# A change to a kernel

A Trainium2 kernel in raw Bass for eight cores. Each change is traced through the code before it is run; then its result is given, and at the end why.

## The inputs

The reference program's inputs, by name, type and shape, before any split over the cores:

~~~text
x: float32 [32, 128, 128]
ctx_1024: float32 [32, 77, 128]
g_xattn: float32 [2]
g_ffn: float32 [2]
L0_xattn_Wq: float32 [128, 128]
L0_xattn_Wkv: float32 [128, 256]
L0_xattn_Wo: float32 [128, 128]
L0_xattn_bo: float32 [128]
L0_ffn_W_enc: float32 [128, 256]
L0_ffn_b_enc: float32 [256]
L0_ffn_W_s2c: float32 [256, 64]
L0_ffn_b_s2c: float32 [64]
L0_ffn_Wr: float32 [64, 8]
L0_ffn_br: float32 [8]
L0_ffn_W1: float32 [8, 64, 128]
L0_ffn_b1: float32 [8, 128]
L0_ffn_W2: float32 [8, 128, 64]
L0_ffn_b2: float32 [8, 64]
L0_ffn_W_c2s: float32 [64, 256]
L0_ffn_b_c2s: float32 [256]
L0_ffn_W_dec: float32 [256, 128]
L0_ffn_b_dec: float32 [128]
L0_ffn_ln_g: float32 [128]
L0_ffn_ln_b: float32 [128]
L1_xattn_Wq: float32 [128, 128]
L1_xattn_bq: float32 [128]
L1_xattn_Wk: float32 [128, 128]
L1_xattn_bk: float32 [128]
L1_xattn_Wv: float32 [128, 128]
L1_xattn_bv: float32 [128]
L1_ffn_Wg: float32 [8, 128]
L1_ffn_routing_bias: float32 [8]
L1_ffn_W1: float32 [8, 341, 128]
L1_ffn_W2: float32 [8, 341, 128]
L1_ffn_W3: float32 [8, 128, 341]
L1_ffn_Ws1: float32 [341, 128]
L1_ffn_Ws2: float32 [341, 128]
L1_ffn_Ws3: float32 [128, 341]
~~~

## The kernel

This version passes the check below. Parts that the changes do not touch are left out, as marked.

~~~python
from contextlib import ExitStack
import numpy as np
import concourse.bass as bass
from concourse import mybir
CORES = 8
BATCHES, T, S, D = 32, 128, 77, 128
B = BATCHES // CORES
NB = 2
G = B // NB
GT = NB * T
AT, AS = B * T, B * S
HEADS = 16
HD = D // HEADS
NQ = 4
QUADS = HEADS // NQ
QR = NQ * HD
# ... lines 17 to 46 left out
RING = 8
PARTS = 4
W3_ORDER = (PARTS - 1, *range(PARTS - 1))
SMALL = [("ws", at[0], at[1], to) for at, to in (
    ((0, 512), 0), ((512, 1024), 512), ((WS["c2s"][0], NS_COLS), WK["c2s"][0]))]
PIECES = SMALL + [(w, i * W1C // PARTS, (i + 1) * W1C // PARTS, i * W1C // PARTS) for w, order in (
    ("w1", range(PARTS)), ("w2", range(PARTS)), ("w3", W3_ORDER)) for i in order]
PIECE = max(b - a for _, a, b, _ in PIECES)
class Signal:
    def __init__(self, sem, per):
        self.sem, self.per = sem, per
    def upto(self, g, k=None):
        return g * self.per + (self.per if k is None else k)
class Norm:
    def __init__(self, signal, sb, name, groups, n, tile, *stages):
        self.n, self.tile = n, tile
# ... lines 63 to 69 stand in the diff
    def mean(self, g, t):
        return self.mv[:, g * self.n + t, 0:1]
    def inverse(self, g, t):
        return self.work[:, 2, g * self.n + t:g * self.n + t + 1]
    def vector_stat(self, nc, g, t):
        nc.vector.bn_stats(self.stats[:, g * self.n + t, :], self.tile(g, t)).then_inc(self.steps.sem, 1)
    def vector_moment(self, nc, dve, g, t):
        dve.wait_ge(self.steps.sem, self.steps.upto(g, t + 1))
        nc.vector.bn_aggr(self.mv[:, g * self.n + t, :], self.stats[:, g * self.n + t, :]).then_inc(self.steps.sem, 1)
    def vector_moments(self, nc, dve, g):
        for t in range(self.n):
            self.vector_stat(nc, g, t)
        for t in range(self.n):
            self.vector_moment(nc, dve, g, t)
    def pool_inverse(self, nc, pool, g, exponent):
        v, y = (self.work[:, k, g * self.n:(g + 1) * self.n] for k in (0, 2))
        pool.wait_ge(self.steps.sem, self.steps.upto(g, 2 * self.n))
        nc.gpsimd.tensor_scalar(v, self.mv[:, g * self.n:(g + 1) * self.n, 1], 1.0, EPS, ALU.mult, ALU.add)\
# ... lines 88 to 93 stand in the diff
            nc.vector.tensor_scalar(out[:, t, :], self.tile(g, t), self.mean(g, t), self.inverse(g, t),
                                    ALU.subtract, ALU.mult).then_inc(self.rows.sem, 1)
    def tensor_turn(self, nc, pe, g, bank, rows, ident):
        for t in range(self.n):
            pe.wait_ge(self.rows.sem, self.rows.upto(g, t + 1))
            last = nc.tensor.transpose(bank[:, t * D:(t + 1) * D], rows[:, t, :], ident)
        last.then_inc(self.turned.sem, 1)
    def scalar_full(self, nc, act, g, bank, out):
        act.wait_ge(self.turned.sem, self.turned.upto(g))
        nc.scalar.copy(out, bank[:, 0:self.n * T]).then_inc(self.full.sem, 1)
    def scalar_high(self, nc, act, g, bank, high):
        act.wait_ge(self.turned.sem, self.turned.upto(g))
        nc.scalar.copy(high, bank[:, 0:self.n * T]).then_inc(self.high.sem, 1)
    def vector_low(self, nc, dve, g, bank, high, low):
        dve.wait_ge(self.high.sem, self.high.upto(g))
        nc.vector.tensor_tensor(low, bank[:, 0:self.n * T], high.bitcast(F32), ALU.subtract).then_inc(self.low.sem, 1)
# ... lines 110 to 112 left out
def unfold_step(nc, dve, unfold, made, g, step, t, v):
# ... lines 114 to 118 left out
    if step == "halve":
        last = nc.vector.tensor_scalar(v, t, -0.5, 0.5, ALU.mult, ALU.add)
# ... lines 121 to 124 left out
    else:
        last = nc.vector.tensor_tensor(t, t, t, ALU.mult)
    last.then_inc(unfold.sem, 1)
class Router:
    def __init__(self, signal, sb, name, k, tri, ident, extra, by_tanh):
# ... lines 130 to 143 left out
        self.steps = signal(f"{name}_steps", 9)
# ... lines 145 to 148 left out
        self.turned = signal(f"{name}_turned", 1)
# ... lines 150 to 152 left out
    def vector_logits(self, nc, dve, g, bank, bias):
        if g:
            dve.wait_ge(self.steps.sem, self.steps.upto(g - 1))
            dve.wait_ge(self.ranks.sem, self.ranks.upto(g - 1))
        nc.vector.tensor_tensor(self.lg[:, :, :], bank[:, 0:NB * E0].rearrange("p (t e) -> p t e", e=E0),
                                bias.rearrange("p (o e) -> p o e", o=1).to_broadcast([T, NB, E0]), ALU.add)\
            .then_inc(self.logits.sem, 1)
    def vector_shift(self, nc, dve, g):
        own = self.lg.rearrange("p t (e o) -> p t e o", o=1).to_broadcast([T, NB, E0, E0])
        other = self.lg.rearrange("p t (o e) -> p t o e", o=1).to_broadcast([T, NB, E0, E0])
        dve.wait_ge(self.logits.sem, self.logits.upto(g))
        nc.vector.tensor_reduce(self.top[:, :], self.lg[:, :, :], AX.X, ALU.max).then_inc(self.steps.sem, 1)
        nc.vector.tensor_tensor(self.eq[:, :, :, :], other, own, ALU.is_equal).then_inc(self.compared.sem, 1)
        nc.vector.tensor_tensor(self.gr[:, :, :, :], other, own, ALU.is_gt).then_inc(self.compared.sem, 1)
        dve.wait_ge(self.steps.sem, self.steps.upto(g, 1))
        nc.vector.tensor_tensor(self.d[:, :, :], self.lg[:, :, :], self.wide(self.top), ALU.subtract)\
            .then_inc(self.steps.sem, 1)
    def scalar_exp(self, nc, act, g):
        act.wait_ge(self.steps.sem, self.steps.upto(g, 2))
        if self.by_tanh:
            nc.scalar.activation(self.ex[:, :, :], self.d[:, :, :], ACT.Tanh, scale=TANH_SCALE).then_inc(self.exp.sem, 1)
# ... lines 174 to 178 left out
    def vector_step(self, nc, dve, g, i):
        if i in UNFOLD_STEPS:
            unfold_step(nc, dve, self.unfold, self.exp, g, i, self.ex[:, :, :], self.d[:, :, :])
        elif i == 0:
# ... lines 183 to 185 left out
            nc.vector.tensor_tensor(eq, eq, tri, ALU.mult).then_inc(self.ranks.sem, 1)
# ... lines 187 to 190 left out
        elif i == 2:
            dve.wait_ge(self.ranks.sem, self.ranks.upto(g))
            nc.vector.tensor_reduce(self.rank[:, :, :], self.gr[:, :, :, :], AX.X, ALU.add).then_inc(self.steps.sem, 1)
        elif i == 3:
            dve.wait_ge(self.steps.sem, self.steps.upto(g, 3))
# ... lines 196 to 199 left out
            nc.vector.scalar_tensor_tensor(out=self.em[:, :, :], in0=self.rank[:, :, :], scalar=self.k - 0.5,
                                           in1=self.ex[:, :, :], op0=ALU.is_lt, op1=ALU.mult).then_inc(self.steps.sem, 1)
        elif i == 4:
            dve.wait_ge(self.steps.sem, self.steps.upto(g, 4))
            nc.vector.tensor_reduce(self.tot[:, :], self.em[:, :, :], AX.X, ALU.add).then_inc(self.steps.sem, 1)
        elif i == 5:
            dve.wait_ge(self.steps.sem, self.steps.upto(g, 5))
            nc.vector.reciprocal(self.tot[:, :], self.tot[:, :]).then_inc(self.steps.sem, 1)
        elif i == 6:
            dve.wait_ge(self.steps.sem, self.steps.upto(g, 6))
            if g:
                dve.wait_ge(self.turned.sem, self.turned.upto(g - 1))
            nc.vector.tensor_tensor(self.d[:, :, :], self.em[:, :, :], self.wide(self.tot), ALU.mult)\
                .then_inc(self.steps.sem, 1)
            nc.vector.tensor_tensor(self.parts[:, :, 0:E0].bitcast(F32R), self.em[:, :, :], self.wide(self.tot), ALU.mult)\
                .then_inc(self.steps.sem, 1)
        else:
            n = self.n
            dve.wait_ge(self.steps.sem, self.steps.upto(g, 8))
            nc.vector.tensor_tensor(self.parts[:, :, n:n + E0].bitcast(F32R), self.d[:, :, :], self.parts[:, :, 0:E0],
                                    ALU.subtract).then_inc(self.steps.sem, 1)
    def tensor_turn(self, nc, pe, g, bank):
        pe.wait_ge(self.steps.sem, self.steps.upto(g))
        for t in range(NB):
            last = nc.tensor.transpose(bank[:, t * T:(t + 1) * T], self.parts[:, t, :], self.ident)
        last.then_inc(self.turned.sem, 1)
    def scalar_keep(self, nc, act, g, bank, out):
        act.wait_ge(self.turned.sem, self.turned.upto(g))
# ... lines 228 to 237 left out
def build(nc, x_d, ctxt_d, gates_d, wa_d, rows_d, const_d, ws_d, wf_d, wl_d, sel0_d, sel1_d, w1_d, w2_d, w3_d, out_d):
    with ExitStack() as ctx:
        def sb(name, shape, dt=F32):
            return ctx.enter_context(nc.sbuf_tensor(name, shape, dt))
        def signal(name, per=1):
            return Signal(ctx.enter_context(nc.semaphore(name)), per)
# ... lines 244 to 264 left out
        def wcol(name, i=0, n=None, rows=128):
            a, b = WF[name]
            return wf[0:rows, a:b] if n is None else wf[0:rows, a + i * n:a + (i + 1) * n]
# ... lines 268 to 282 left out
        zeroed = signal("zeroed")
        exponent_set = signal("exponent_set")
        sel0_zeroed, parts_zeroed, sel1_zeroed, rows_zeroed = (
            signal("sel0_zeroed"), signal("parts_zeroed", 2), signal("sel1_zeroed"), signal("rows_zeroed", 2))
        idle_ready = signal("idle_ready")
        half_b = sb("half_b", [128, 4])
        gl = sb("gl", [128, 2, D])
        f_xn = sb("f_xn", [T, G, NB, D])
        f_xt = sb("f_xt", [D, G, GT])
        te, tm = sb("te", [128, 2, GT]), sb("tm", [128, 2, GT])
        half_w = sb("half_w", [128, 2 * 2 * M0 + 2 * D])
        ones = sb("ones", [128, 128])
        idle = sb("idle", [128, 512], BF16)
        c_bias, dec_row = sb("c_bias", [128, 1]), sb("dec_row", [128, D])
        c32 = sb("c32", [128, GT])
        cs = sb("cs", [128, G, GT], F32R)
# ... lines 299 to 305 stand in the diff
        halves, gl_ready = signal("halves", 2), signal("gl_ready")
        bias_made, bias_ready = signal("bias_made"), signal("bias_ready", 2)
        enc_made, enc_tanh = signal("enc_made"), signal("enc_tanh", 2)
        c_made, c_full, c_high, c_ready, l_made = (signal(n) for n in ("c_made", "c_full", "c_high", "c_ready", "l_made"))
        z_made, g_made, r_ready, hp_ready, y_made = (
            signal(n, E0) for n in ("z_made", "g_made", "r_ready", "hp_ready", "y_made"))
        ys_high, ys_ready, m_made, d_made = (signal(n) for n in ("ys_high", "ys_ready", "m_made", "d_made"))
        m_tanh, dn_ready, f_bias, f_done = signal("m_tanh", 2), signal("dn_ready", NB), signal("f_bias"), signal("f_done", NB)
        bqs, bvt = sb("bqs", [128, 1]), sb("bvt", [128, D])
        kt, v1 = sb("kt", [D, AS]), sb("v1", [S, AT])
# ... lines 316 to 322 stand in the diff
        small_ready = signal("small_ready", 4)
        k1_made, k1_ready, v1_made, v1_ready = (signal(n) for n in ("k1_made", "k1_ready", "v1_made", "v1_ready"))
        q1_made, q1_ready, s_made, s_top, ss1_ready, ex1_ready, ex1_tanh = (
            signal(n) for n in ("q1_made", "q1_ready", "s_made", "s_top", "ss1_ready", "ex1_ready", "ex1_tanh"))
        ex1_halved, ex1_inverse, ex1_unfold = (signal(n) for n in ("ex1_halved", "ex1_inverse", "ex1_unfold"))
        tot_steps, p_turned, pt_ready, o_made, a_bias = (
            signal("tot_steps", 3), signal("p_turned"), signal("pt_ready"), signal("o_made"), signal("a_bias"))
        a_done, l1_made = signal("a_done", NB), signal("l1_made")
        h1_made, h2_made, gate_made, si_ready, ab_ready, ag_ready, ah_ready, al_ready, down_made = (
            signal(n, CH) for n in ("h1_made", "h2_made", "gate_made", "si_ready", "ab_ready", "ag_ready", "ah_ready",
                                    "al_ready", "down_made"))
        al_last = signal("al_last")
        od_ready, od_turned, x_out, stored = signal("od_ready"), signal("od_turned"), signal("x_out"), signal("stored", 16)
        a0_norm = Norm(signal, sb, "a0_norm", 1, B, lambda g, t: x[:, t, :], "rows")
        x_turned, xt_ready = signal("x_turned"), signal("xt_ready")
        k_made, kcs, kf_ready, kb_ready = signal("k_made", 2), signal("kcs", 2), signal("kf_ready"), signal("kb_ready", NQ - 1)
# ... lines 339 to 366 left out
        with ExitStack() as l1:
# ... lines 368 to 372 left out
            a_xn, b_xn = sb1("a_xn", [T, NB, D]), sb1("b_xn", [T, NB, D])
# ... lines 374 to 417 left out
        with nc.Block() as block:
            @block.sync
            def _(sp_):
# ... lines 421 to 440 left out
                for g in range(G):
# ... lines 442 to 444 left out
                sp_.wait_ge(stored.sem, 16 * G)
            @block.gpsimd
            def _(pool):
# ... lines 448 to 457 left out
                def ffn_bias(g):
                    pool.wait_ge(gl_ready.sem, 1)
                    pool.wait_ge(f_norm.rows.sem, f_norm.rows.upto(g))
                    nc.gpsimd.tensor_tensor(xh_of(g), xh_of(g), gl[:, 1:2, :].to_broadcast([T, NB, D]), ALU.add)\
                        .then_inc(f_bias.sem, 1)
                def attention_bias(g):
                    pool.wait_ge(small_ready.sem, 4)
                    pool.wait_ge(a_norm.rows.sem, a_norm.rows.upto(g))
# ... lines 466 to 480 left out
                nc.gpsimd.memset(sel0[:, :].bitcast(F32), 0.0).then_inc(sel0_zeroed.sem, 1)
                nc.gpsimd.memset(router0.parts[:, :, :], 0.0).then_inc(parts_zeroed.sem, 1)
                nc.gpsimd.memset(router1.parts[:, :, :], 0.0).then_inc(parts_zeroed.sem, 1)
                pool.wait_ge(sel0_zeroed.sem, 1)
                nc.gpsimd.dma_start(sel0[0:2 * E0, :], sel0_d.bitcast(F32R)).then_inc(sel0_in.sem, 16)
                pool.wait_ge(zeroed.sem, 3)
                nc.gpsimd.memset(vx[:, :, :, HD:HD + 1], 1.0).then_inc(zeroed.sem, 1)
                pool.wait_ge(exponent_set.sem, 1)
                a0_norm.pool_inverse(nc, pool, 0, exponent)
                pool.wait_ge(zeroed.sem, 4)
                pool.wait_ge(v_part.sem, 2)
                nc.gpsimd.tensor_tensor(vx_parts[:, :, :, 2, 0:HD], vr1.rearrange(heads, b=B, h=HEADS),
                                        vx_parts[:, :, :, 1, 0:HD], ALU.subtract).then_inc(v_third.sem, 1)
                pool.wait_ge(v_third.sem, 1)
                for u in range(UNITS):
# ... lines 496 to 504 stand in the diff
                        nc.gpsimd.memset(sel1[:, :].bitcast(F32), 0.0).then_inc(sel1_zeroed.sem, 1)
                ffn_bias(0)
                after_attention0(pool)
                pool.wait_ge(sel1_zeroed.sem, 1)
                nc.gpsimd.dma_start(sel1[0:2 * (E1 + 1), :], sel1_d.bitcast(F32R)).then_inc(sel1_in.sem, 16)
                piece_low_(small)
                ffn_bias(1)
                for i in range(small + 1, small + 3):
                    piece_low_(i)
# ... lines 514 to 519 stand in the diff
                b_norm.pool_inverse(nc, pool, 0, exponent)
                d_norm.pool_inverse(nc, pool, 1, exponent)
                for i in range(after_w2 - 2, after_w2 + 2):
                    piece_low_(i)
                for n in range(G * CH - LAST):
# ... lines 525 to 530 stand in the diff
                        piece_low_(after_w2 + 2)
                    if n == 8:
                        piece_low_(after_w2 + 3)
                    if n == 5:
                        attention_bias(1)
            @block.scalar
            def _(act):
                def exps(u):
                    act.wait_ge(t_full.sem, u + 1)
                    if u >= 2:
                        act.wait_ge(p2_ready.sem, u - 1)
                    nc.scalar.activation(p32[:, u % 2, :], bank_t[u % 2][0:S, :], ACT.Exp)
                    if u >= 4:
                        act.wait_ge(pv_done.sem, u - 3)
                    nc.scalar.activation(p1[:, u % 4, :], bank_t[u % 2][0:S, :], ACT.Exp).then_inc(p1_ready.sem, 1)
                def turned(b):
                    act.wait_ge(on_turned.sem, b + 1)
                    nc.scalar.copy(ot[:, b % 2, :], bank_w[:, 0:T]).then_inc(ot_ready.sem, 1)
# ... lines 549 to 554 stand in the diff
                    act.wait_ge(enc_made.sem, g + 1)
                    if g == 0:
                        act.wait_ge(halves.sem, 2)
                    if g:
                        act.wait_ge(c_made.sem, g)
                    for i in range(2):
                        nc.scalar.activation(te[:, i, :], bank_f[g][:, i * GT:(i + 1) * GT], ACT.Tanh,
                                             bias=half_b[:, i:i + 1], scale=0.5).then_inc(enc_tanh.sem, 1)
                def front_input(g):
                    act.wait_ge(c_made.sem, g + 1)
                    if g == 0:
                        act.wait_ge(bias_ready.sem, 2)
                    if g:
                        act.wait_ge(l_made.sem, g)
                        act.wait_ge(c_ready.sem, g)
                    nc.scalar.activation(c32[:, :], bank_f[g][:, 0:GT], ACT.Identity, bias=c_bias[:, :])\
                        .then_inc(c_full.sem, 1)
                    nc.scalar.activation(cs[:, g, :], bank_f[g][:, 0:GT], ACT.Identity, bias=c_bias[:, :])\
# ... lines 573 to 575 left out
                def relu(n):
# ... lines 577 to 579 left out
                    nc.scalar.activation(r[:, n % 2, :], bank_z[n % 2][:, 0:GT], ACT.Relu, bias=wcol("b1", n % E0, 1))\
# ... lines 581 to 586 left out
                def tail_tanh(g):
# ... lines 588 to 590 left out
                    for i in range(2):
                        nc.scalar.activation(tm[:, i, :], bank_c[:, i * GT:(i + 1) * GT], ACT.Tanh,
                                             bias=half_b[:, 2 + i:3 + i], scale=0.5).then_inc(m_tanh.sem, 1)
                def a_turned_rows(g):
                    if g:
                        act.wait_ge(q1_made.sem, g)
                    a_norm.scalar_full(nc, act, g, bank_p, a_xt[:, :])
                def a_queries(g):
# ... lines 599 to 603 left out
                    nc.scalar.activation(qt[:, :], bank_p[:, 0:GT], ACT.Identity, bias=bqs[:, :], scale=D ** -0.5)\
                        .then_inc(q1_ready.sem, 1)
                def a_exps(g):
# ... lines 607 to 610 left out
                    if g:
                        nc.scalar.activation(ex1[:, :, :], ss1[:, :, :], ACT.Tanh, scale=TANH_SCALE)\
# ... lines 613 to 649 left out
                for j in range(NQ - 1):
                    nc.scalar.activation(kb[:, j, :, :], kf.rearrange("d (b s) -> d b s", b=B), ACT.Copy,
                                         scale=cc("mask")[:, j:j + 1]).then_inc(kb_ready.sem, 1)
# ... lines 653 to 656 left out
                act.wait_ge(v_rest.sem, 1)
                nc.scalar.copy(vx_parts[:, :, :, 1, 0:HD], vr1.rearrange(heads, b=B, h=HEADS)).then_inc(v_part.sem, 1)
                for u in range(UNITS):
                    exps(u)
                    if u == 0:
                        queries_turned(1)
                    if u == 2:
                        act.wait_ge(small_in.sem, 32)
                        nc.scalar.activation(tg[:, :], g_raw[:, :], ACT.Tanh).then_inc(gate_tanh.sem, 1)
                        act.wait_ge(wf_in.sem, 16)
                        nc.scalar.mul(half_w[:, :], wf[:, WF["s2c"][0]:WF["dec"][1]], 0.5).then_inc(halves.sem, 1)
                        nc.scalar.mul(half_b[:, :], wf[:, WF["b_enc"][0]:WF["b_c2s"][1]], 0.5).then_inc(halves.sem, 1)
                    if u in (2 * QUADS - 1, 3 * QUADS - 1):
                        turned(u // QUADS - 1)
                    if u == 6:
                        act.wait_ge(bias_made.sem, 1)
# ... lines 673 to 678 stand in the diff
                piece_high_(0)
                front_input(0)
                piece_high_(1)
                turned(B - 1)
                act.wait_ge(k1_made.sem, 1)
                nc.scalar.activation(kt[:, :], bank_s[0][:, 0:AS], ACT.Identity, bias=lcol("bk")).then_inc(k1_ready.sem, 1)
                piece_high_(2)
                nc.scalar.mul(gl.rearrange("p a d -> p (a d)"), wf[:, WF["ln_g"][0]:WF["ln_b"][1]], tg[:, 2:3])\
                    .then_inc(gl_ready.sem, 1)
                act.wait_ge(v1_made.sem, 1)
                nc.scalar.copy(v1[:, :], bank_s[1][0:S, :]).then_inc(v1_ready.sem, 1)
                router0.scalar_exp(nc, act, 0)
                piece_high_(small)
# ... lines 692 to 697 stand in the diff
                for e in range(2, E0):
                    relu(e)
                    if e == 4:
                        front_input(1)
                    if e in (3, 6):
                        piece_high_(small + e // 3)
                tail_high(0)
                router0.scalar_exp(nc, act, 1)
                piece_high_(small + 3)
                tail_tanh(0)
                relu(E0)
                front_keep(1)
# ... lines 710 to 715 stand in the diff
                a_queries(0)
                tail_high(1)
                a_exps(0)
                a_turned(0)
                tail_tanh(1)
                for i in range(small + 6, after_w2 + 2):
                    piece_high_(i)
                nc.scalar.activation(table[:, :], tg[:, 0:1], ACT.Silu)
                b_high(0)
                router1.scalar_exp(nc, act, 0)
                for n in range(G * CH):
                    silu(n)
                    if n == 9:
                        a_exps(1)
                    if n == 21:
                        router1.scalar_exp(nc, act, 1)
                    if n >= 2:
                        chunk_high(n - 2)
                    if n == 2:
                        piece_high_(after_w2 + 2)
                    if n == 5:
# ... lines 737 to 742 stand in the diff
                        a_queries(1)
                    if n == 11:
                        a_turned(1)
                    if n == 18:
                        b_high(1)
                    if n == CH:
                        b_keep(1)
                    if n == CH + DOWN_LAG:
                        output(0)
                chunk_high(G * CH - 2)
                chunk_high(G * CH - 1)
                output(1)
            @block.vector
            def _(dve):
                def rotate(made, n, table, out, of, batches, done):
                    dve.wait_ge(made.sem, n)
                    out = out.rearrange("d (b t) -> d b t", b=batches)
                    nc.vector.tensor_tensor(
                        out, of.rearrange("d (b t) -> d b t", b=batches),
                        cc(table).rearrange("d (o t) -> d o t", o=1).to_broadcast(list(out.shape)), ALU.mult)\
# ... lines 763 to 768 left out
                def shift(u):
# ... lines 770 to 777 left out
                    parts = bank_o[b % 2][:, 0:HEADS * VP].rearrange("t (h n c) -> t h c n", h=HEADS, n=3)
                    nc.vector.tensor_reduce(sums(), parts, AX.X, ALU.add).then_inc(o_sum.sem, 1)
                def output_inverse(b):
                    dve.wait_ge(o_sum.sem, b + 1)
                    nc.vector.reciprocal(rec[:, b % 2, :], sums()[:, :, HD]).then_inc(o_rec.sem, 1)
                def output_divide(b):
                    dve.wait_ge(o_rec.sem, b + 1)
                    if b >= 2:
                        dve.wait_ge(on_turned.sem, b - 1)
                    nc.vector.tensor_tensor(on[:, b % 2, :, :], sums()[:, :, 0:HD],
                                            rec[:, b % 2, :].rearrange("t (h o) -> t h o", o=1)
                                            .to_broadcast([T, HEADS, HD]), ALU.mult).then_inc(on_ready.sem, 1)
                def residual0(b):
                    dve.wait_ge(w_done.sem, b + 1)
                    nc.vector.scalar_tensor_tensor(out=x[:, b, :], in0=bank_w[:, T:T + D], scalar=tg[:, 0:1],
                                                   in1=x[:, b, :], op0=ALU.mult, op1=ALU.add).then_inc(x_done.sem, 1)
# ... lines 794 to 801 stand in the diff
                    low = cs[M0:128, g, :]
                    nc.vector.tensor_tensor(low, c32[M0:128, :], low.bitcast(F32), ALU.subtract).then_inc(c_ready.sem, 1)
                def front_logits(g):
                    dve.wait_ge(l_made.sem, g + 1)
                    router0.vector_logits(nc, dve, g, bank_f[g], wcol("br"))
                    router0.vector_shift(nc, dve, g)
                def gated0(n):
                    dve.wait_ge(r_ready.sem, n + 1)
                    dve.wait_ge(g_made.sem, n + 1)
                    if n >= 3:
                        dve.wait_ge(y_made.sem, n - 2)
                    nc.vector.tensor_tensor(hp[:, n % 3, :], bank_g[n % 2][:, 0:GT], r[:, n % 2, :], ALU.mult)\
                        .then_inc(hp_ready.sem, 1)
                def tail_low(g):
                    dve.wait_ge(ys_high.sem, g + 1)
                    nc.vector.tensor_tensor(ys[M0:128, :], bank_y[M0:128, 0:GT], ys[M0:128, :].bitcast(F32), ALU.subtract)\
                        .then_inc(ys_ready.sem, 1)
                def tail_centre(g, t):
                    dve.wait_ge(gl_ready.sem, 1)
                    if g:
                        dve.wait_ge(f_done.sem, f_done.upto(g - 1))
                    dve.wait_ge(d_norm.steps.sem, d_norm.steps.upto(g, NB + t + 1))
                    nc.vector.scalar_tensor_tensor(out=dn[:, t, :], in0=bank_dec[g][:, t * D:(t + 1) * D],
                                                   scalar=d_norm.mean(g, t), in1=gl[:, 0, :], op0=ALU.subtract,
                                                   op1=ALU.mult).then_inc(dn_ready.sem, 1)
                def tail_add(g):
                    dve.wait_ge(d_norm.steps.sem, d_norm.steps.upto(g))
                    dve.wait_ge(dn_ready.sem, dn_ready.upto(g))
                    dve.wait_ge(f_bias.sem, g + 1)
                    for t in range(NB):
                        nc.vector.scalar_tensor_tensor(out=x[:, g * NB + t, :], in0=dn[:, t, :],
                                                       scalar=d_norm.inverse(g, t), in1=x[:, g * NB + t, :],
                                                       op0=ALU.mult, op1=ALU.add).then_inc(f_done.sem, 1)
# ... lines 835 to 844 stand in the diff
                    nc.vector.tensor_reduce(top[:, :], scores, AX.X, ALU.max).then_inc(s_top.sem, 1)
                    dve.wait_ge(s_top.sem, g + 1)
                    if g:
                        dve.wait_ge(ex1_ready.sem, g)
                    nc.vector.tensor_tensor(ss1[:, :, :], scores,
                                            top.rearrange("t (b o) -> t b o", o=1).to_broadcast([T, NB, S]),
                                            ALU.subtract).then_inc(ss1_ready.sem, 1)
                def a_halve():
                    dve.wait_ge(ex1_tanh.sem, 1)
                    nc.vector.tensor_scalar(ss1[:, :, :], ex1[:, :, :], -0.5, 0.5, ALU.mult, ALU.add)\
                        .then_inc(ex1_halved.sem, 1)
                def a_invert(t):
                    dve.wait_ge(ex1_halved.sem, 1)
                    nc.vector.reciprocal(ss1[:, t, :], ss1[:, t, :]).then_inc(ex1_inverse.sem, 1)
                def a_unfold():
                    dve.wait_ge(ex1_inverse.sem, NB)
                    nc.vector.tensor_scalar(ex1[:, :, :], ss1[:, :, :], -1.0, None, ALU.add).then_inc(ex1_unfold.sem, 1)
                    for k in range(2):
                        dve.wait_ge(ex1_unfold.sem, k + 1)
                        nc.vector.tensor_tensor(ex1[:, :, :], ex1[:, :, :], ex1[:, :, :], ALU.mult)\
                            .then_inc(ex1_unfold.sem, 1)
                def a_totals(g):
# ... lines 867 to 876 left out
                    nc.vector.tensor_scalar(tot[:, :], tot[:, :], tg[:, 1:2], None, ALU.mult).then_inc(tot_steps.sem, 1)
                def a_residual(g):
# ... lines 879 to 881 left out
                    for t in range(NB):
                        nc.vector.scalar_tensor_tensor(out=x[:, g * NB + t, :], in0=bank_p[:, t * D:(t + 1) * D],
                                                       scalar=tot[:, t:t + 1], in1=x[:, g * NB + t, :], op0=ALU.mult,
# ... lines 885 to 888 left out
                def b_rows(g):
                    if g:
                        dve.wait_ge(b_norm.turned.sem, g)
                    b_norm.vector_rows(nc, dve, g, b_xn[:, :, :])
# ... lines 893 to 898 left out
                def product(n):
# ... lines 900 to 906 left out
                    nc.vector.tensor_tensor(out, bank_h2[n % 2][:, 0:GT], si[:, n % 2, :], ALU.mult)\
                        .then_inc(ab_ready.sem, 1)
                def gated1(n):
# ... lines 910 to 915 left out
                    nc.vector.tensor_tensor(ag[:, n % 3, :], bank_gate[:, 0:GT], ab[:, n % 3, :], ALU.mult)\
                        .then_inc(ag_ready.sem, 1)
                def add_output(g):
                    dve.wait_ge(od_turned.sem, g + 1)
                    nc.vector.scalar_tensor_tensor(out=xh_of(g), in0=bank_p[:, 0:GT].rearrange("t (b d) -> t b d", b=NB),
                                                   scalar=tg[:, 3:4], in1=xh_of(g), op0=ALU.mult, op1=ALU.add)\
                        .then_inc(x_out.sem, 1)
                def rows0(t):
                    nc.vector.tensor_scalar(xn[:, t, :], x[:, t, :], a0_norm.mean(0, t), a0_norm.inverse(0, t),
                                            ALU.subtract, ALU.mult).then_inc(a0_norm.rows.sem, 1)
# ... lines 926 to 928 left out
                def quad_queries(c, g):
                    rows = slice(c * QR, (c + 1) * QR)
                    dve.wait_ge(qcs.sem, 2 * g + 2)
                    nc.vector.tensor_tensor(half(qz[rows, c, :], g), bank_q[g][1][rows, 0:GT], half(qc[rows, :], g), ALU.add)\
# ... lines 933 to 940 left out
                dve.wait_ge(a0_norm.steps.sem, a0_norm.steps.upto(0))
# ... lines 942 to 949 left out
                nc.vector.tensor_scalar(kb[:, NQ - 1, :, :], kf.rearrange("d (b s) -> d b s", b=B),
                                        cc("mask")[:, NQ - 1:NQ], None, ALU.mult).then_inc(kb_last.sem, 1)
# ... lines 952 to 955 left out
                for u in range(UNITS):
                    maximum(u)
                    shift(u)
# ... lines 959 to 973 left out
                        output(u // QUADS - 2)
                    if u in (2 * QUADS + 2, 3 * QUADS + 2):
                        if u // QUADS == 2:
                            dve.wait_ge(gate_tanh.sem, 1)
                        residual0(u // QUADS - 2)
                        if u // QUADS == 3:
                            front_norm(0)
                    if u == 2 * QUADS + 1:
                        dve.wait_ge(wl_in.sem, 16)
                        dve.wait_ge(parts_zeroed.sem, 2)
                        nc.vector.memset(router1.parts[:, :, E1:E1 + 1], 1.0).then_inc(small_ready.sem, 1)
                        nc.vector.memset(router1.parts[:, :, 2 * E1 + 1:2 * E1 + 2], 0.0).then_inc(small_ready.sem, 1)
                        nc.vector.tensor_scalar(bqs[:, :], lcol("bq"), D ** -0.5, None, ALU.mult)\
                            .then_inc(small_ready.sem, 1)
                        dve.wait_ge(gate_tanh.sem, 1)
# ... lines 989 to 995 stand in the diff
                front_logits(0)
# ... lines 997 to 1003 stand in the diff
                    if e == 5:
                        front_input_low(1)
                tail_low(0)
                front_logits(1)
                router0.vector_gates(nc, dve, 1)
                dve.wait_ge(d_made.sem, 1)
                d_norm.vector_moments(nc, dve, 0)
                for t in range(NB):
                    tail_centre(0, t)
                for e in range(E0):
# ... lines 1014 to 1021 stand in the diff
                a_totals(0)
                a_residual(0)
                b_norm_(0)
                dve.wait_ge(d_made.sem, G)
                d_norm.vector_moments(nc, dve, 1)
                b_rows(0)
                for t in range(NB):
                    tail_centre(1, t)
                b_low(0)
                b_logits(0)
                router1.vector_step(nc, dve, 0, router1.plan[0])
                for n in range(G * CH):
                    if 2 <= n < G * CH - 1:
                        gated1(n - 2)
                    if n == 10:
                        a_invert(1)
                    router_steps = router1.plan[slice(*ROUTER_STEPS.get(n, (0, 0)))]
                    for k in router_steps[:1]:
                        router1.vector_step(nc, dve, 1, k)
                    product(n)
                    if n == G * CH - 2:
                        gated1(n - 1)
                    if n == 0:
                        for k in router1.plan[1:6]:
                            router1.vector_step(nc, dve, 0, k)
                        tail_add(1)
                    if n == 1:
                        dve.wait_ge(f_done.sem, f_done.upto(1))
                        for t in range(NB):
                            a_norm.vector_stat(nc, 1, t)
                            router1.vector_step(nc, dve, 0, router1.plan[6 + t])
                        for t in range(NB):
                            a_norm.vector_moment(nc, dve, 1, t)
# ... lines 1055 to 1062 stand in the diff
                        a_halve()
                        a_invert(0)
                    if n == 10:
                        a_unfold()
                    if n == 11:
                        a_totals(1)
                    if n == 12:
                        a_residual(1)
                    if n == 13:
                        b_norm_(1)
                    if n == 17:
                        b_rows(1)
                    if n == 19:
                        b_low(1)
                    if n == 20:
                        b_logits(1)
# ... lines 1079 to 1082 left out
                for n in range(G * CH - LAST, G * CH):
# ... lines 1084 to 1088 left out
            def _(pe):
# ... lines 1090 to 1139 left out
                def front_turn(g):
                    f_norm.tensor_turn(nc, pe, g, bank_f[g], f_xn[:, g, :, :], ident)
                def front_encode(g):
                    pe.wait_ge(f_norm.full.sem, g + 1)
# ... lines 1144 to 1232 left out
                def tail_decode_rows(g):
                    if g == 0:
                        pe.wait_ge(router0.ready.sem, 1)
                    else:
                        pe.wait_ge(hp_ready.sem, G * E0)
# ... lines 1238 to 1248 left out
                def a_turn(g):
# ... lines 1250 to 1253 left out
                    a_norm.tensor_turn(nc, pe, g, bank_p, a_xn, ident)
                def a_queries(g):
                    pe.wait_ge(a_norm.full.sem, g + 1)
# ... lines 1257 to 1267 left out
                def a_turn_weights(g):
# ... lines 1269 to 1272 left out
                    if g == 0:
                        pe.wait_ge(router0.ready.sem, G)
# ... lines 1275 to 1288 left out
                def b_logits(g):
                    pe.wait_ge(b_norm.full.sem, g + 1)
# ... lines 1291 to 1299 left out
                def up(n):
# ... lines 1301 to 1303 left out
                    if n == 0:
                        pe.wait_ge(piece_low.sem, after_w2)
                        pe.wait_ge(r_ready.sem, G * E0)
                        pe.wait_ge(hp_ready.sem, G * E0)
                    if n == 1:
                        pe.wait_ge(dn_ready.sem, dn_ready.upto(G - 1))
# ... lines 1310 to 1313 left out
                    if n >= 2:
                        if n < G * CH - 1:
# ... lines 1316 to 1319 left out
                def spread_gate1(n):
# ... lines 1321 to 1323 left out
                    if c == 0:
                        if g == 0:
                            pe.wait_ge(sel1_in.sem, 16)
                            pe.wait_ge(ys_ready.sem, G)
# ... lines 1328 to 1340 left out
                def last_down(chunks):
                    out = bank_d[G - 1][:, 0:GT]
# ... lines 1343 to 1347 left out
                    for n in chunks:
                        if n >= G * CH - LAST:
                            pe.wait_ge(al_last.sem, n + 1 - (G * CH - LAST))
                        else:
                            pe.wait_ge(al_ready.sem, n + 1)
                        nc.tensor.matmul(out, w_of(w3h, w3l, ORDER[n])[0], al[:, n % 4, :], start=False,
                                         stop=n == G * CH - 1).then_inc(down_made.sem, 1)
                def turn_output(g):
                    pe.wait_ge(od_ready.sem, g + 1)
                    pe.wait_ge(router1.logits.sem, G)
# ... lines 1358 to 1370 left out
                def turn_queries(g):
                    if g:
                        pe.wait_ge(v_rest.sem, 1)
                    for t in range(NB):
                        pe.wait_ge(a0_norm.rows.sem, g * NB + t + 1)
# ... lines 1376 to 1478 left out
                for n in range(G * CH):
                    up(n)
                    if n == G * CH - 2:
# ... lines 1482 to 1506 left out
                down(G * CH - DOWN_LAG)
                last_down(range(G * CH - DOWN_LAG + 1, G * CH))
# ... lines 1509 to 1511 left out
def _constants():
# ... lines 1513 to 1522 left out
    scale = np.float32(HD ** -0.5)
    put("ident", np.eye(128, dtype=np.float32))
    put("cosq", cos * scale)
    put("sinq", sin * scale)
# ... lines 1527 to 1538 left out
def _pack(at, total, parts, rows=128):
    out = np.zeros((rows, total), np.float32)
# ... lines 1541 to 1545 left out
def _weights(i):
# ... lines 1547 to 1550 left out
    rows = lambda v: np.broadcast_to(v.reshape(1, -1), (128, v.size))
# ... lines 1552 to 1556 left out
    wf = _pack(WF, NF_COLS, {
# ... lines 1558 to 1561 left out
        "b_c2s": i["L0_ffn_b_c2s"].reshape(2, 128).T, "br": rows(i["L0_ffn_br"]),
        "ln_g": rows(i["L0_ffn_ln_g"]), "ln_b": rows(i["L0_ffn_ln_b"])})
    wl = _pack(WL, NL_COLS, {
        "q": i["L1_xattn_Wq"].T, "k": i["L1_xattn_Wk"].T, "v": i["L1_xattn_Wv"].T,
        "bq": i["L1_xattn_bq"].reshape(128, 1), "bk": i["L1_xattn_bk"].reshape(128, 1), "bv": rows(i["L1_xattn_bv"]),
        "wg": i["L1_ffn_Wg"].T, "rb": rows(i["L1_ffn_routing_bias"])})
# ... lines 1568 to 1573 left out
    return {
        "gates": np.broadcast_to(np.concatenate([i["g_xattn"], i["g_ffn"]]).reshape(1, 4), (128, 4)),
        "wa": np.concatenate([wq, wq[:, swap], wk, wk[:, swap], wv, i["L0_xattn_Wo"]], 1),
        "rows": np.concatenate([i["L0_xattn_bo"], i["L0_ffn_b_dec"]]).reshape(1, 2 * D), "const": const, "ws": ws,
        "wf": wf, "wl": wl, "sel0": sel0, "sel1": sel1, "w1": w1, "w2": w2,
        "w3": w3.reshape(CH, 128, D).transpose(1, 0, 2).reshape(128, W1C)}
def kernel(**inputs):
# ... lines 1581 to 1585 left out
    for core in range(CORES):
        own = slice(core * B, (core + 1) * B)
        in_maps.append({"in_x": np.ascontiguousarray(i["x"][own]),
                        "in_ctxt": np.ascontiguousarray(i["ctx_1024"][own].reshape(AS, D).T), **weights})
# ... lines 1590 to 1595 left out
~~~

## The check

Each version is built for the chip and then run in the instruction-level simulator with its race detector on. The run must end, and the outputs must be finite and agree with the reference within bounds. A version can fail by a data race, a semaphore race, a deadlock, NaN or inf, wrong values, a read of memory that it has not written, or a refusal by the build. The simulator fills memory that was never written with NaN and refuses most reads of bytes that still belong to an earlier tile.

## Change 1, to the kernel above

~~~diff
--- before.py
+++ after.py
@@ -63,7 +63,8 @@
         self.stats = sb(f"{name}_stats", [128, groups * n, 6])
         self.mv = sb(f"{name}_mv", [128, groups * n, 2])
         self.work = sb(f"{name}_work", [128, 3, groups * n])
-        self.steps = signal(f"{name}_steps", 2 * n + 2)
+        self.by_scalar = "shift" in stages
+        self.steps = signal(f"{name}_steps", 2 * n + (4 if self.by_scalar else 2))
         self.rows, self.turned, self.full, self.high, self.low = (
             signal(f"{name}_{stage}", n if stage == "rows" else 1) if stage in stages else None
             for stage in ("rows", "turned", "full", "high", "low"))
@@ -88,6 +89,19 @@
             .then_inc(self.steps.sem, 1)
         pool.wait_ge(self.steps.sem, self.steps.upto(g, 2 * self.n + 1))
         nc.gpsimd.tensor_tensor(y, v, exponent[:, 0:self.n], ALU.pow).then_inc(self.steps.sem, 1)
+    def pool_shift(self, nc, pool, g):
+        own = slice(g * self.n, (g + 1) * self.n)
+        pool.wait_ge(self.steps.sem, self.steps.upto(g, 2 * self.n + 2))
+        nc.gpsimd.tensor_scalar(self.work[:, 1, own], self.mv[:, own, 0], -1.0, None, ALU.mult).then_inc(self.steps.sem, 1)
+        pool.wait_ge(self.steps.sem, self.steps.upto(g, 2 * self.n + 3))
+        nc.gpsimd.tensor_tensor(self.work[:, 1, own], self.work[:, 1, own], self.work[:, 2, own], ALU.mult)\
+            .then_inc(self.steps.sem, 1)
+    def scalar_rows(self, nc, act, g, out):
+        act.wait_ge(self.steps.sem, self.steps.upto(g))
+        for t in range(self.n):
+            nc.scalar.activation(out[:, t, :], self.tile(g, t), ACT.Identity,
+                                 bias=self.work[:, 1, g * self.n + t:g * self.n + t + 1], scale=self.inverse(g, t))\
+                .then_inc(self.rows.sem, 1)
     def vector_rows(self, nc, dve, g, out):
         dve.wait_ge(self.steps.sem, self.steps.upto(g))
         for t in range(self.n):
@@ -299,7 +313,8 @@
         gt0 = sb("gt0", [128, G, GT], F32R)
         ys = sb("ys", [128, GT], F32R)
         dn = sb("dn", [T, NB, D])
-        f_norm = Norm(signal, sb, "f_norm", G, NB, lambda g, t: x[:, g * NB + t, :], "rows", "turned", "full")
+        f_norm = Norm(signal, sb, "f_norm", G, NB, lambda g, t: x[:, g * NB + t, :], "rows", "turned", "full",
+                      "shift")
         bank_dec = [banks[7], banks[3]]
         d_norm = Norm(signal, sb, "d_norm", G, NB, lambda g, t: bank_dec[g][:, t * D:(t + 1) * D])
         router0 = Router(signal, sb, "router0", K0, cc("tri"), ident, 0, False)
@@ -316,7 +331,8 @@
         top, tot = sb("top", [T, NB]), sb("tot", [T, NB])
         xh1, xl1 = sb("xh1", [D, G, GT], F32R), sb("xl1", [D, G, GT], F32R)
         gt1 = sb("gt1", [128, G, GT], F32R)
-        a_norm = Norm(signal, sb, "a_norm", G, NB, lambda g, t: x[:, g * NB + t, :], "rows", "turned", "full")
+        a_norm = Norm(signal, sb, "a_norm", G, NB, lambda g, t: x[:, g * NB + t, :], "rows", "turned", "full",
+                      "shift")
         b_norm = Norm(signal, sb, "b_norm", G, NB, lambda g, t: x[:, g * NB + t, :], "rows", "turned", "full", "high",
                       "low")
         router1 = Router(signal, sb, "router1", K1, cc("tri"), ident, 1, True)
@@ -496,9 +512,11 @@
                     second_part(u)
                     if u == UNITS - 4:
                         f_norm.pool_inverse(nc, pool, 0, exponent)
+                        f_norm.pool_shift(nc, pool, 0)
                 for i in range(small):
                     if i == small - 1:
                         f_norm.pool_inverse(nc, pool, 1, exponent)
+                        f_norm.pool_shift(nc, pool, 1)
                     piece_low_(i)
                     if i == 1:
                         pool.wait_ge(pv_done.sem, UNITS)
@@ -514,6 +532,7 @@
                 d_norm.pool_inverse(nc, pool, 0, exponent)
                 piece_low_(small + 3)
                 a_norm.pool_inverse(nc, pool, 0, exponent)
+                a_norm.pool_shift(nc, pool, 0)
                 for i in range(small + 4, after_w2 - 2):
                     piece_low_(i)
                 attention_bias(0)
@@ -525,6 +544,7 @@
                     chunk_low(n)
                     if n == 1:
                         a_norm.pool_inverse(nc, pool, 1, exponent)
+                        a_norm.pool_shift(nc, pool, 1)
                     if n == 11:
                         b_norm.pool_inverse(nc, pool, 1, exponent)
                     if n == 3:
@@ -549,6 +569,12 @@
                 def piece_high_(i):
                     act.wait_ge(piece_in[i % RING].sem, 16 * (i // RING + 1))
                     nc.scalar.copy(piece(high_of, i), came(i)).then_inc(piece_high.sem, 1)
+                def front_rows(g):
+                    f_norm.scalar_rows(nc, act, g, f_xn[:, g, :, :])
+                def a_rows(g):
+                    if g:
+                        act.wait_ge(a_norm.turned.sem, g)
+                    a_norm.scalar_rows(nc, act, g, a_xn[:, :, :])
                 def front_turned(g):
                     f_norm.scalar_full(nc, act, g, bank_f[g], f_xt[:, g, :])
                 def front_tanh(g):
@@ -673,6 +699,7 @@
                         nc.scalar.activation(c_bias[:, :], bank_m[:, 0:1], ACT.Identity, bias=wcol("b_s2c"))\
                             .then_inc(bias_ready.sem, 1)
                         nc.scalar.copy(dec_row[:, :], bank_m[:, 2:2 + D]).then_inc(bias_ready.sem, 1)
+                front_rows(0)
                 front_turned(0)
                 turned(B - 2)
                 front_tanh(0)
@@ -692,6 +719,7 @@
                 after_attention0(act)
                 relu(0)
                 front_keep(0)
+                front_rows(1)
                 front_turned(1)
                 relu(1)
                 front_tanh(1)
@@ -710,6 +738,8 @@
                 relu(E0 + 1)
                 for e in range(2, E0):
                     relu(E0 + e)
+                    if e == 5:
+                        a_rows(0)
                     if e % 3 == 0:
                         piece_high_(small + 3 + e // 3)
                 a_turned_rows(0)
@@ -737,6 +767,8 @@
                         piece_high_(after_w2 + 3)
                     if n == 3:
                         b_keep(0)
+                    if n == 5:
+                        a_rows(1)
                     if n == 6:
                         a_turned_rows(1)
                     if n == 7:
@@ -794,8 +826,6 @@
                 def front_norm(g):
                     dve.wait_ge(x_done.sem, NB * (g + 1))
                     f_norm.vector_moments(nc, dve, g)
-                def front_rows(g):
-                    f_norm.vector_rows(nc, dve, g, f_xn[:, g, :, :])
                 def front_input_low(g):
                     dve.wait_ge(c_full.sem, g + 1)
                     dve.wait_ge(c_high.sem, g + 1)
@@ -835,10 +865,6 @@
                 def a_norm_(g):
                     dve.wait_ge(f_done.sem, f_done.upto(g))
                     a_norm.vector_moments(nc, dve, g)
-                def a_rows(g):
-                    if g:
-                        dve.wait_ge(a_norm.turned.sem, g)
-                    a_norm.vector_rows(nc, dve, g, a_xn[:, :, :])
                 def a_shift(g):
                     scores = bank_p[:, 0:NB * S].rearrange("t (b s) -> t b s", b=NB)
                     dve.wait_ge(s_made.sem, g + 1)
@@ -989,7 +1015,6 @@
                         nc.vector.tensor_scalar(bvt[:, :], lcol("bv"), tg[:, 1:2], None, ALU.mult)\
                             .then_inc(small_ready.sem, 1)
                 output(B - 2)
-                front_rows(0)
                 residual0(B - 2)
                 output(B - 1)
                 front_input_low(0)
@@ -997,7 +1022,6 @@
                 residual0(B - 1)
                 front_norm(1)
                 router0.vector_gates(nc, dve, 0)
-                front_rows(1)
                 after_attention0(dve)
                 for e in range(E0):
                     gated0(e)
@@ -1014,8 +1038,6 @@
                     if e == 3:
                         tail_add(0)
                         a_norm_(0)
-                    if e == 6:
-                        a_rows(0)
                     gated0(E0 + e)
                 a_shift(0)
                 tail_low(1)
@@ -1055,8 +1077,6 @@
                             router1.vector_step(nc, dve, 0, router1.plan[8 + t])
                         for k in router1.plan[10:]:
                             router1.vector_step(nc, dve, 0, k)
-                    if n == 5:
-                        a_rows(1)
                     if n == 8:
                         a_shift(1)
                     if n == 9:
~~~

### Trace

1. Hunks in order.
- `Norm.__init__`: `steps` per group becomes 2n+4 when "shift" is in the stages.
- New `pool_shift` (GpSimd, `work[:, 1]`) and `scalar_rows` (ScalarE, reads `x`, `work[:, 1]`, `work[:, 2]`; writes rows; increments `rows`).
- `f_norm` and `a_norm` gain "shift".
- GpSimd: four `pool_shift` calls, each directly after its `pool_inverse`.
- ScalarE: defines `front_rows` and `a_rows`, called before `front_turned(0)`, before `front_turned(1)`, at e == 5, and at n == 5.
- VectorE: both definitions and all four calls go.

2. Counts, with n = NB = 2. Stats give 1 and 2, moments 3 and 4, `pool_inverse` 5 and 6, `pool_shift` 7 and 8. `pool_shift` waits for `upto(g, 6)` and then `upto(g, 7)`; `scalar_rows` waits for `upto(g)`, which is 8 for g = 0 and 16 for g = 1. For g = 1 the moments wait for 9 and 10, `pool_inverse` for 12 and 13, `pool_shift` for 14 and 15. `b_norm`, `d_norm` and `a0_norm` have no "shift" and keep 2n+2. The arithmetic agrees.

3. Are the new operands legal and written? `work` is [128, 3, groups*n]; `pool_inverse` uses rows 0 and 2, so row 1 is free. `mv[:, own, 0]` is written by `bn_aggr`, before count 4. Everything `pool_shift` touches is SBUF, which GpSimd may reach. Its second instruction reads what the first wrote; the Trainium skill's GPSIMD page warns that consecutive Pool instructions do not order the cores, and the wait for 7 covers that. The activation takes [128, 1] fp32 columns as bias and scale; the ScalarE page allows per-partition pointers for both. It computes inverse*x + (-mean*inverse), the same row up to rounding. Identity writes fp32 SBUF, as the old instruction did.

4. Could group 1's VectorE increments mix with group 0's late GpSimd ones? The removed `front_rows(0)` made VectorE wait for all of group 0 before `front_norm(1)`. Now `front_norm(1)` itself waits only for `x_done` 4. If its stats ran while group 0 stood at 6, `pool_shift`'s waits could be met by them. VectorE order is now `output(B - 2)`, `residual0(B - 2)`, `output(B - 1)`, `front_input_low(0)`, `front_logits(0)`, `residual0(B - 1)`, `front_norm(1)`. `front_input_low(0)` has `dve.wait_ge(c_full.sem, g + 1)`. `c_full` is incremented by ScalarE in `front_input(0)`, behind `front_rows(0)`, whose wait is `steps` >= 8. So count 8 precedes the first stat of group 1.

5. The same question for `a_norm`. VectorE does `a_norm_(0)` at e == 3 and `a_norm.vector_stat(nc, 1, t)` at n == 1. In between stands `a_shift(0)`, waiting for `s_made` 1. The scores need the queries, and `q1_ready` is incremented in ScalarE's `a_queries(0)`, after `a_rows(0)` and its wait for 8. The PE scores lines are left out, but scores from queries need that copy. Group 0 is complete in time.

6. Reads of `x` on ScalarE. `front_rows(0)` reads x[:, 0:2]; `front_norm(0)` waits for `x_done` 2 before its stats, and count 8 follows those. `a_rows(1)` reads x[:, 2:4]; VectorE waits for `f_done.upto(1)` before the stats. Overwriting: `ffn_bias` waits for `f_norm.rows.upto(g)` and `attention_bias` for `a_norm.rows.upto(g)`; both counters now come from ScalarE's rows, two per group, so the wait covers the new reader. `tail_add` follows through `f_bias`. The waits in `a_residual` are left out; nothing in the diff alters them.

7. Destinations. `f_xn` has a slice per g, never written twice. `a_xn` is one buffer: `a_rows(1)` keeps `act.wait_ge(a_norm.turned.sem, g)`. `a_xn` lives in the `l1` stack, which may reuse the first attention's space; ScalarE runs `after_attention0(act)` before `relu(0)`, well ahead of `a_rows(0)`. That function's body is left out.

8. Does PE lose an ordering it got from VectorE's rows? `front_turn(0)` writes `bank_f[0]`. Rows now imply `front_norm(0)` on VectorE and, through ScalarE's queue, all `exps` up to u = 15; `t_full` 16 needs `shift(15)` first. What is no longer implied is `output(B - 2)`, which reads `bank_o[0]`. Whether `bank_f[0]` is that bank is left out, as are any further PE waits. `front_turn(1)` still implies `residual0(B - 1)`, since `front_norm(1)` follows it. `a_turn(1)` implies `a_residual(0)`, which precedes the n == 1 stats.

9. Deadlock at `front_rows(0)`? GpSimd's `f_norm.pool_inverse(0)` comes after `second_part(12)`; it waits for VectorE's u == 14. ScalarE's `exps(15)` waits for `p2_ready` 14, from GpSimd's later units, which do not wait for ScalarE's rows. PE must issue its turn of unit 15 before `front_turn(0)`; its main order is left out.

10. `front_rows(1)` stands after `relu(0)` and `front_keep(0)`. Those need PE's z(0) and router turn. Were `front_turn(1)` ahead of them on PE, a cycle would close, since rows formerly came from VectorE without them. The PE order is not printed; the ScalarE order puts `front_turned(1)` after both, in the old version too, which suggests the same order on PE without proving it. On GpSimd, `pool_shift(1)` at i == 2 needs only `front_norm(1)`, and `piece_low_(0)`, `piece_low_(1)` before it need earlier `piece_high_` copies.

11. `a_rows(0)` at e == 5: `relu(E0 + 5)` precedes it. Formerly rows came after `gated0(E0 + 5)`, which needs that relu anyway. GpSimd needs `piece_low_(small + 3)`, whose high copy ScalarE issued before `tail_tanh(0)`. VectorE reaches `a_norm_(0)` at e == 3, before `gated0(E0 + 3)`. No printed cycle.

12. `a_rows(1)` at n == 5: it needs `silu(5)` and `chunk_high(3)`, which the old place also needed through `product(5)` and `gated1(3)`. GpSimd's `pool_shift(1)` follows `chunk_low(1)`, fed by `chunk_high(1)` at ScalarE's n == 3. `attention_bias(1)` comes at GpSimd's n == 5, later than the shift. No cycle.

13. Leftovers: every printed VectorE call of the removed functions is gone; the ScalarE definitions precede their calls. Semaphore names and buffers do not grow.

14. Weighing. No printed line yields a fault. The riskiest new access pair is the `steps` counter of `f_norm` across groups, closed by `dve.wait_ge(c_full.sem, g + 1)`. The residual risks are the unprinted PE order around `front_turn(1)` (deadlock) and, less, the bank behind `bank_f[0]`. The forecast is a pass.

Verdict before the run: it passes the check (chance of passing: 77 in 100).

### Result

The version passed the check. It also gave the right result on a Trainium2 chip.

## Why change 1 passed

A near version failed with a data race:

~~~text
RaceCondition: Single-core race (core 0)
READ(f_norm_work) without proper synchronization with prior op WRITE(f_norm_work) which is Pool instruction #36, but this READ is only synchronized with Pool instructions through #35.
Prior Instruction I-155 :  PL TensorTensor wait:S[f_norm_steps]>=6 out=[dt.float32@f_norm_work_set+4:[[12, 128], [1, 2]]] in=[dt.float32@f_norm_mv_set:[[8, 128], [2, 2]], dt.float32@f_norm_work_set+8:[[12, 128], [1, 2]]] op=AluOpType.mult 
[cut]
~~~

From that version to this one:

~~~diff
--- before.py
+++ after.py
@@ -65,5 +65,5 @@
         self.work = sb(f"{name}_work", [128, 3, groups * n])
         self.by_scalar = "shift" in stages
-        self.steps = signal(f"{name}_steps", 2 * n + (3 if self.by_scalar else 2))
+        self.steps = signal(f"{name}_steps", 2 * n + (4 if self.by_scalar else 2))
         self.rows, self.turned, self.full, self.high, self.low = (
             signal(f"{name}_{stage}", n if stage == "rows" else 1) if stage in stages else None
@@ -93,6 +93,7 @@
         own = slice(g * self.n, (g + 1) * self.n)
         pool.wait_ge(self.steps.sem, self.steps.upto(g, 2 * self.n + 2))
-        nc.gpsimd.tensor_tensor(self.work[:, 1, own], self.mv[:, own, 0], self.work[:, 2, own], ALU.mult)
-        nc.gpsimd.tensor_scalar(self.work[:, 1, own], self.work[:, 1, own], -1.0, None, ALU.mult)\
+        nc.gpsimd.tensor_scalar(self.work[:, 1, own], self.mv[:, own, 0], -1.0, None, ALU.mult).then_inc(self.steps.sem, 1)
+        pool.wait_ge(self.steps.sem, self.steps.upto(g, 2 * self.n + 3))
+        nc.gpsimd.tensor_tensor(self.work[:, 1, own], self.work[:, 1, own], self.work[:, 2, own], ALU.mult)\
             .then_inc(self.steps.sem, 1)
     def scalar_rows(self, nc, act, g, out):
~~~

The riskiest place is `pool_shift`: its `tensor_tensor` reads `work[:, 1, own]`, which the `tensor_scalar` just before it on Pool wrote. `pool.wait_ge(self.steps.sem, self.steps.upto(g, 2 * self.n + 3))` keeps it right: with n = 2 it asks for count 7 of group 0, and only that `tensor_scalar`'s `.then_inc` raises 6 to 7. The second instruction raises it to 8, which `scalar_rows` awaits, so the signal is 2n + 4 per group.

The near version had 2n + 3: its `tensor_tensor` carried no increment and no wait followed. The message names that instruction, I-155, waiting for `f_norm_steps` >= 6, writing `work` at +4 (row 1, group 0), as Pool #36. The reader is cut; it must be the next `tensor_scalar`, ordered only through #35, the `pow` whose increment makes 6, because the one other reader of row 1, `scalar_rows`, waits for the 7 that this `tensor_scalar` itself raises. The rule, that a later Pool read needs proper synchronization with the prior Pool write (here, a wait on the writer's completion), comes here from the message.

The second risk, group 1's increments meeting group 0's waits, is closed on VectorE by `front_input_low(0)`'s wait on `c_full`, which ScalarE raises after `front_rows(0)`, and for `a_norm` by `a_shift(0)`'s wait on `s_made`, which PE, in lines left out, can raise only from queries that ScalarE copies after `a_rows(0)`. The version passed and was right on a chip; the near version on a chip: not run.

The trace in hindsight. Step 3 decided it: "the wait for 7 covers that" is the line the near version lacked. Its counts recount correctly, as do those of steps 2, 4 and 5.

False, step 10: "`pool_shift(1)` at i == 2 needs only `front_norm(1)`", beside earlier pieces; `pool.wait_ge(pv_done.sem, UNITS)` at i == 1 also stands before it. It closes no cycle, as the pass shows.

Steps 8, 9 and 10 rested on the left-out PE order and the bank of `bank_f[0]`; step 7 on the body of `after_attention0`; step 5 on the left-out PE scores; step 12 on the bodies of `silu`, `chunk_high` and `gated1`. No printed line makes `gated1(3)` need `chunk_high(3)`, as step 12 says; that `gated1` writes `ag` and raises `ag_ready` suggests the reverse. The pass settles these doubts for the simulator, and the chip run gave the right result.

To carry over. When a normalisation stage on Pool gains a second instruction that reads the first one's output, and no explicit drain stands between the two, check that the first carries an increment, that a wait for that exact count stands between, and that the per-group total was raised to match.
